# A change to a kernel

A Trainium2 kernel in raw Bass. Each change is traced through the code before it is run; then its result is given, and at the end why.

## The inputs

From the reference program:

~~~python
kernel_name = 'mk_gnn_ffn_d2_gnn_r8_c04f3a'
~~~

The reference program's inputs, by name, type and shape:

~~~text
x: float32 [1250, 768]
src: int32 [20000]
dst: int32 [20000]
L0_gnn_W0: float32 [768, 768]
L0_gnn_al0: float32 [12, 64]
L0_gnn_ar0: float32 [12, 64]
L0_gnn_b0: float32 [768]
L0_gnn_W1: float32 [768, 768]
L0_gnn_al1: float32 [12, 64]
L0_gnn_ar1: float32 [12, 64]
L0_gnn_b1: float32 [768]
L0_gnn_W2: float32 [768, 768]
L0_gnn_al2: float32 [1, 768]
L0_gnn_ar2: float32 [1, 768]
L0_gnn_b2: float32 [768]
L0_ffn_router_w: float32 [8, 768]
L0_ffn_w1: float32 [8, 256, 768]
L0_ffn_w2: float32 [8, 768, 256]
L1_gnn_W1: float32 [768, 2048]
L1_gnn_a1_src: float32 [4, 512]
L1_gnn_a1_dst: float32 [4, 512]
L1_gnn_b1: float32 [2048]
L1_gnn_W2: float32 [2048, 768]
L1_gnn_a2_src: float32 [1, 768]
L1_gnn_a2_dst: float32 [1, 768]
L1_gnn_b2: float32 [768]
L1_ffn_Wg: float32 [768, 8]
L1_ffn_W1: float32 [8, 768, 384]
L1_ffn_b1: float32 [8, 384]
L1_ffn_W2: float32 [8, 384, 768]
L1_ffn_b2: float32 [8, 768]
~~~

## The kernel

This version passes the check below. Parts that the changes do not touch are left out, as marked.

~~~python
from contextlib import ExitStack
import numpy as np
import concourse.bass as bass
from concourse import mybir
F32 = mybir.dt.float32
BF16 = mybir.dt.bfloat16
I16 = mybir.dt.int16
I32 = mybir.dt.int32
ALU = mybir.AluOpType
ACT = mybir.ActivationFunctionType
AX = mybir.AxisListType
N = 1250
P = 125
T = N // P
HALF = N // 2
HT = T // 2
E = 20000
EP = 125
PER = 4
GROUPS = E // (PER * EP)
C = 768
CK = C // 128
EX = 8
NONE = -1.0e30
TINY = 1.0e-30
EPS = 1e-5
RING = 4
YG = 3
SLOPE = 0.2
ST = 128
MAX_TILES = (2 * N) // ST + EX
MIN_TILES = -(-2 * N // ST)
LIST = 32
DECAY_STEP = 1.0 - 0.9
BAL_EPS = 0.01
ADD_AT = [3, 5, 7, 9]
ADDS, TURNS = 2 * len(ADD_AT), 2 * (T - len(ADD_AT))
def of_vector(j):
    return sum(v % T in ADD_AT for v in range(j))
def rectified(j):
    return j - of_vector(j)
def split(total, parts):
    out, at = [], 0
    for n in range(parts):
        w = -(-(total - at) // (parts - n))
        w += w % 2 if at + w < total else 0
        out.append((at, w))
        at += w
    return out
class Step:
    def __init__(self, eng, sem):
        self.eng, self.sem, self.base, self.k = eng, sem, 0, 0
    def add(self, instruction):
        instruction.then_inc(self.sem, 1)
        self.k += 1
    def wait(self):
        self.eng.wait_ge(self.sem, self.base + self.k)
    def enter(self, i, per_round):
        self.kept = self.base + self.k
        self.base, self.k, self.per = self.kept + i * per_round, 0, per_round
    def leave(self, rounds):
        assert self.k == self.per, (self.k, self.per)
        self.base, self.k = self.kept + rounds * self.per, 0
class Gat:
    def __init__(self, name, heads, width, k_tiles, prep, spill, add_z, signals, before):
        self.inner = before if before is not None and before.batched else None
        self.name, self.H, self.D, self.KT = name, heads, width, k_tiles
        self.F = heads * width
# ... lines 69 to 87 left out
        self.totals = dict(
            w_in=[16] * 2, v_in=self.vectors, scored=T, x_in=[16 * HT * (not spill and self.inner is None)] * 2, x_free=T, half_prep=T, mid=T, prepped=T, tp_ready=G * T, xt_ready=G * T,
            zp_ready=NC * T, z_ready=NC * T, ones=1, spilled=[16 * HT * spill] * 2, elt_ready=3 * told, elt_sb=3 * told, scaled=1, el_out=16 * told,
            elb_in=[16 * n for n in of_dma], r_ready=heads, rt_ready=laid, rt_sb=laid, r_out=[16 * n for n in of_dma],
# ... lines 92 to 94 left out
            er_in=[16 * n * self.batched for n in of], r2_in=[48 * heads * self.batched] * 2, z_in=[16 * n * spill for n in of_dma], e_ready=2 * T * heads, leaned=2 * T * heads * (not self.batched),
            p_ready=2 * T * heads, p_free=2 * heads, ag_ready=banks, out_done=banks, stored=[8 * banks * (heads > 1 and not self.batched)] * 2)
        self.since = {k: [0, 0] if isinstance(v, list) else 0 for k, v in self.totals.items()}
        if before is not None:
            for k in self.totals:
                had, more = before.since[k], before.totals[k]
                self.since[k] = [x + y for x, y in zip(had, more)] if isinstance(had, list) else had + more
        self.el_spread = signals["el_spread"]
        self.r_first = signals["r_first"]
# ... lines 104 to 187 left out
def graph_transformer(nc, A, out):
    ctx = ExitStack()
    with ctx:
        sems = []
        def sem(name):
            s = ctx.enter_context(nc.semaphore(name))
            sems.append(s)
            return s
        def sb(name, shape, dt=F32):
            return ctx.enter_context(nc.sbuf_tensor(name, shape, dt))
        AT = sb("edge_counts", [P, T, N], I16)
        MB = sb("no_edge_bias", [P, T, N], BF16)
# ... lines 200 to 206 left out
        ARENA = 38400
        arena = sb("arena", [128, ARENA])
        def carve(at, parts, width):
            assert at + width <= ARENA, (at, width)
            return arena[0:parts, at:at + width]
        P_AT, P_W = 0, 12500
        Z_AT, Z_W = P_AT + P_W, 10260
        S_AT = Z_AT + Z_W
        Z_END = Z_AT + T * (C + 1)
        ROWS_FROM = Z_AT + T * 12 * 65
        HEADS_AT = ROWS_FROM + 2 * N
        ACC_AT = S_AT + 2 * N + 6 * HALF
        XN_AT = ACC_AT + T * C
        KEPT_AT = Z_AT + T * 513
        MADE_AT = KEPT_AT + 304
        YG_AT = MADE_AT + 2 * 2048
        assert YG_AT + YG * 2 * C + CK * 2 * P + 384 <= ACC_AT
        Ph = [carve(P_AT + h * T * HALF, P, T * HALF).rearrange("p (s d) -> p s d", s=T) for h in range(2)]
        psum = ctx.enter_context(nc.psum_tensor("psum", [128, 8 * 512], F32))
        banks = [psum[:, i * 512:(i + 1) * 512] for i in range(8)]
        def dram(name, shape, dt=F32):
            return nc.dram_tensor(name, shape, dt, kind="Internal").ap()
# ... lines 229 to 292 left out
        for n, L in enumerate(layers):
# ... lines 294 to 371 left out
        for n, M in enumerate(moes):
# ... lines 373 to 378 left out
            def weights_at(at, u):
                M.w1s[u] = carve(at, 128, CK * M.I).rearrange("p (k i) -> p k i", k=CK)
                M.w2s[u] = carve(at + CK * M.I, 128, M.IC * C).rearrange("p (k f) -> p k f", k=M.IC)
                return at + CK * M.I + M.IC * C
# ... lines 383 to 388 left out
            at = weights_at(at + 3 * C + M.IC * ST, 0)
            assert at <= Z_AT and xt_late + 2 * CK * P <= P_AT + T * HALF
            M.acc = carve(ACC_AT, P, T * C).rearrange("p (t f) -> p t f", t=T)
            xt_at = [ACC_AT + (T - 2 + t % 2) * C if t < HT else xt_late + (t % 2) * CK * P for t in range(T)]
# ... lines 393 to 450 left out
        ge = carve(at + 2, GROUPS, T + 1)
        has = carve(at + 14, GROUPS, T)
        rng = carve(at + 24, GROUPS, 2 * T)
        red = carve(at + 44, 2 * T, 1)
        row = carve(at + 46, 1, 2 * T)
        tab_f = carve(at + 70, 1, 4 * T)
        tab = carve(at + 120, 1, 4 * T).bitcast(I32)
        at += 160
        gjunk = carve(at, GROUPS, PER * EP)
        at += PER * EP
        oh_s = [carve(at + u * HALF, EP, N // 2).bitcast(BF16) for u in range(PER)]
        at += PER * HALF
        oh_d = [carve(at + u * 64, EP, 63).bitcast(BF16)[:, 0:P] for u in range(PER)]
        at += PER * 64
        zero = carve(at, EP, 300).bitcast(BF16)
        at += 300
        a_blk = [carve(at + u * N, P, N) for u in range(2)]
        cuts = split(N, 3)
        CUT = (HALF + 1) // 2
        gs = {n: sem("graph_" + n) for n in (
            "in", "float", "et_ready", "et_sb", "ranges", "ranges_t", "zero",
            "oh", "used", "blk_ready", "blk_sb", "bias", "at_ready", "at_sb", "loops")}
        v_step = sem("vector_step")
        y_clear = sem("y_clear")
        block = ctx.enter_context(nc.Block())
        MAX_STEPS = [0, 1, 3, 4, 6, 7, 9, 10, 12, 13]
        ROWS_AT = 15
        TURN_EARLY, ROWS_EARLY = 11, 12
        NODES_AT = {3: [0], 4: [1], 5: [2, 3], 6: [4, 5], 7: [6], 8: [7], 9: [8]}
        def apart(e):
            e.nop(nofuse=True)
        def graph_sync(e):
            e.dma_start(ident[:, :], A["ident"]).then_inc(gs["in"], 16)
            e.dma_start(iota, over(A["nodes"])).then_inc(gs["in"], 16)
            e.dma_start(lim, A["group_limits"]).then_inc(gs["in"], 16)
            e.dma_start(spread[:, :], A["spread"]).then_inc(gs["in"], 16)
            for j, name in enumerate(("dst", "src")):
                e.dma_start(e_nat[j], A[name].rearrange("(j e) -> j e", j=GROUPS)).then_inc(gs["in"], 16)
        def load_projection(e, L, part):
            rows = slice(part * L.KT // 2, (part + 1) * L.KT // 2)
            e.dma_start(L.w_sb[:, rows, :], L.W.rearrange("(k p) f -> p k f", p=128)[:, rows, :]).then_inc(L.w_in[part], 16)
        def load_vectors(e, L):
            for u, r in enumerate((L.al, L.ar)):
                e.dma_start(L.al_b[u].rearrange("p h d -> p (h d)"), over(r.rearrange("h d -> (h d)"))).then_inc(L.v_in, 16)
            if L.src_bias is not None:
                e.dma_start(L.xbias, over(L.src_bias)).then_inc(L.v_in, 16)
        def load_residual(e, L, M):
            e.wait_ge(L.r_ready, L.since["r_ready"] + 1)
            e.dma_start(M.wr, M.router.rearrange("(k p) e -> p k e", p=128)).then_inc(M.c_in, 16)
            e.dma_start(M.rbias, over(M.raw_bias)).then_inc(M.c_in, 16)
            e.dma_start(M.lanes, over(A["lanes"])).then_inc(M.c_in, 16)
            e.dma_start(M.order, over(A["order"])).then_inc(M.c_in, 16)
            e.dma_start(M.steps, over(A["steps"])).then_inc(M.c_in, 16)
            e.dma_start(M.node, A["node_ids"]).then_inc(M.c_in, 16)
            e.dma_start(M.before, A["before"]).then_inc(M.c_in, 16)
            if M.bias:
                e.dma_start(M.b1, A["L1_b1"]).then_inc(M.c_in, 16)
            with e.Fori(0, HT) as i:
                for u in range(2):
                    t = 2 * i + u
                    e.wait_ge(L.out_done, L.since["out_done"] + t + 1)
                    e.dma_start(M.rawt[u], by_tile(M.res)[:, t, :]).then_inc(M.x_in[u], 16)
        def gat_sync(e, L):
            if not L.spill:
                load_vectors(e, L)
            if not L.spill and L.inner is None:
                with e.Fori(0, HT) as i:
                    for u in range(2):
                        t = 2 * i + u
                        e.wait_ge(L.x_free, L.since["x_free"] + t + 1)
                        e.dma_start(L.xin[u], by_tile(L.src)[:, t, :]).then_inc(L.x_in[u], 16)
            if L.H == 1:
                load_residual(e, L, L.moe)
                return
            e.wait_ge(L.elt_sb, L.since["elt_sb"] + 3)
            e.dma_start(el_rows[0:2 * L.H, :], L.elt[0:2 * L.H, :]).then_inc(L.el_out, 16)
            e.wait_ge(L.el_out, L.since["el_out"] + 16)
            def load_el(h, u):
                e.dma_start(L.elb[u], over(el_rows[h, :])).then_inc(L.elb_in[u], 16)
            def load_er(h, u):
                e.dma_start(L.erb[u], over(el_rows[h + L.H, :])).then_inc(L.er_in[u], 16)
            def lay_r2(h, u, i, first, more):
                e.wait_ge(L.rt_sb, L.since["rt_sb"] + h + 1)
                apart(e)
                e.dma_start(r_rows[h, :, :], L.rt[u]).then_inc(L.r_out[u], 16)
                e.wait_ge(L.r_out[u], L.since["r_out"][u] + 16 * (i + 1))
                apart(e)
                if not isinstance(i, int) or i > 0:
                    e.wait_ge(L.added, L.since["added"] + ADDS * (h - 1))
                    apart(e)
                for rows, r in ((L.rb1, 0), (L.rb2, 1)):
                    e.dma_start(rows[u], over(r_rows[h, r * T:(r + 1) * T, :].rearrange("t p -> (t p)"))).then_inc(L.rb2_in[u], 16)
                for half in range(2):
                    if not first:
                        e.wait_ge(L.t_ready, L.since["t_ready"] + TURNS * (h - 1) + TURNS // 2 * (half + 1))
                        apart(e)
                    for v in range(3):
                        e.dma_start(L.r2[half][P:P + 1, v, :],
                                    r_rows[h, T + half * HT:T + (half + 1) * HT, :].rearrange("(o t) p -> o (t p)", o=1)
                                    ).then_inc(L.r2_in[half], 16)
                    if half == 0 and more:
                        load_el(h + 2, u)
            def move_r(h, u, i):
                e.wait_ge(L.rt_sb, L.since["rt_sb"] + h)
                e.dma_start(r_rows[h, :, :], L.rt[u]).then_inc(L.r_out[u], 16)
                e.wait_ge(L.r_out[u], L.since["r_out"][u] + 16 * (i + u))
                apart(e)
                e.dma_start(L.rb[u], over(r_rows[h, :, :].rearrange("(r t) p -> r (t p)", r=2))).then_inc(L.rb_in[u], 16)
            def load_z(h, u):
                e.dma_start(L.zh[u][:, :, 0:L.D], by_tile(z_heads[h, :, :])).then_inc(L.z_in[u], 16)
            if L.batched:
                load_el(0, 0)
            load_el(1, 1)
            if L.batched:
                load_er(0, 0)
                load_er(1, 1)
                lay_r2(0, 0, 0, True, True)
                lay_r2(1, 1, 0, False, True)
                def rows_of(h, u, i, more):
                    e.wait_ge(L.relued, L.since["relued"] + TURNS * (h - 1))
                    apart(e)
                    load_er(h, u)
                    lay_r2(h, u, i, False, more)
                with e.Fori(1, L.H // 2 - 1) as i:
                    for u in range(2):
                        rows_of(2 * i + u, u, i, True)
                for u in range(2):
                    rows_of(L.H - 2 + u, u, L.H // 2 - 1, False)
                return
# ... lines 580 to 584 left out
            move_r(1, 1, 0)
            with e.Fori(1, L.H // 2) as i:
                for u in range(2):
                    h = 2 * i + u
                    e.wait_ge(L.r_ready, L.since["r_ready"] + h - 1)
                    load_el(h, u)
                    e.wait_ge(L.p_free, L.since["p_free"] + 2 * h)
                    load_z(h, u)
# ... lines 593 to 595 left out
        def span(e, M, x):
            return (e.value_load(M.span[0:1, bass.ds(x, 1)], min_val=0, max_val=MAX_TILES),
                    e.value_load(M.span[0:1, bass.ds(x + EX, 1)], min_val=0, max_val=MAX_TILES))
        def all_tiles(e, M):
            return e.value_load(M.span[0:1, 2 * EX - 1:2 * EX], min_val=1, max_val=MAX_TILES)
        def moe_sync(e, M, following):
            def load_w(x, u):
                e.dma_start(M.w1s[u], M.w1[x, :, :].rearrange("(k p) i -> p k i", p=128)).then_inc(M.w_in[u], 16)
                e.dma_start(M.w2s[u], M.w2[x, :, :].rearrange("(k p) f -> p k f", p=128)).then_inc(M.w_in[u], 16)
# ... lines 605 to 610 left out
            def store_outputs(x):
                lo, hi = span(e, M, x)
                with e.Fori(lo, hi) as g:
                    e.wait_ge(M.y_sb, g + 2)
                    apart(e)
                    e.dma_start(y_rows.rearrange("(g p) f -> p g f", p=ST)[:, g, :], M.y).then_inc(M.y_out, 16)
            with e.Fori(0, EX // 2 - 1) as i:
                for u in range(2):
                    store_outputs(2 * i + u)
# ... lines 620 to 637 left out
            for t in range(4):
                e.wait_ge(M.y_done, t + 1)
                e.dma_start(by_tile(M.dst)[:, t, :], M.acc[:, t, :]).then_inc(M.stored, 16)
                if t % 2:
                    e.wait_ge(M.stored, 16 * (t + 1))
            with e.Fori(4, T) as t:
                e.wait_ge(M.y_done, t + 1)
                e.dma_start(by_tile(M.dst)[:, t, :], M.acc[:, t, :]).then_inc(M.stored, 16)
            e.wait_ge(M.stored, 16 * T)
        def previous_stored(e, L):
            for u in range(2):
                e.wait_ge(L.stored[u], L.since["stored"][u] + L.totals["stored"][u])
        def p_is_free(e, L):
            e.wait_ge(L.p_free, L.since["p_free"] + 2 + 2 * L.H)
        def gat_to_gat(e, L, following):
            e.wait_ge(L.p_free, L.since["p_free"] + 2 + 2 * L.H - 1)
            load_projection(e, following, 0)
            if following.KT * following.F > T * HALF:
                p_is_free(e, L)
            load_projection(e, following, 1)
            if following.inner is None:
                previous_stored(e, L)
            gat_sync(e, following)
# ... lines 661 to 676 left out
        def gat_gpsimd(e, L):
            def store(h):
                for half in range(2):
                    for d in range(HT):
                        j = half * HT + d
                        e.wait_ge(L.out_done, L.since["out_done"] + 2 + T * h + j + 1)
                        e.dma_start(by_tile(L.dst)[:, j, bass.ds(h * L.D, L.D)],
                                    L.og[j % 2][:, 0:L.D]).then_inc(L.stored[j % 2], 16)
            if L.spill:
                with e.Fori(0, L.H) as h:
                    store(h)
        def moe_gpsimd(e, M):
# ... lines 689 to 697 left out
            n = all_tiles(e, M)
            with e.Fori(0, n) as g:
                e.wait_ge(M.xg_in, 16 * g + 16)
                apart(e)
# ... lines 702 to 715 left out
        def _(e):
            e.sem_inc(gs["oh"], PER * GROUPS)
            e.sem_inc(gs["used"], PER * GROUPS + PER)
            L = layers[0]
# ... lines 720 to 723 left out
            e.sem_inc(L.out_done, 2)
            with e.Fori(MIN_TILES, MAX_TILES) as g:
                e.dma_start(y_rows.rearrange("(g p) f -> p g f", p=ST)[:, g, :], A["no_outputs"]).then_inc(y_clear, 16)
            for M in moes:
# ... lines 728 to 739 left out
        def graph_tensor(e):
# ... lines 741 to 753 left out
            for b in range(T):
# ... lines 755 to 760 left out
                for c, (_, w) in enumerate(cuts):
                    e.matmul(acc[c], zero[:, 0:P], zero[:, P:P + w], start=True, stop=False)
                with e.Fori(lo, hi) as j:
                    for u in range(PER):
                        e.wait_ge(gs["oh"], PER * (before + j) + u + 1)
# ... lines 766 to 774 left out
        def graph_turn(e, b):
            e.wait_ge(gs["blk_sb"], b + 1)
            for g in range(3):
                if 3 * b + g >= 2:
                    e.wait_ge(gs["at_sb"], 3 * b + g - 1)
                bank = banks[6 + (3 * b + g) % 2]
                for s in range(4 * g, min(T, 4 * g + 4)):
                    ins = e.transpose(bank[0:P, (s % 4) * P:(s % 4 + 1) * P], a_blk[b % 2][:, s * P:(s + 1) * P],
                                      ident[0:P, 0:P])
                ins.then_inc(gs["at_ready"], 1)
        def two_ahead(e, body):
            with e.Fori(0, HT - 1) as i:
                for u in range(2):
                    body(2 * i + u, u, False)
            for t in (T - 2, T - 1):
                body(t, t % 2, True)
        def block_exponents(j):
            mid = (5 + 2 * (j % 2)) * 512
            return psum[0:P, mid - CUT:mid - CUT + HALF]
        def gat_tensor(e, L):
            G, NC = len(L.groups), len(L.chunks)
            def transposes(t, u):
                e.wait_ge(L.prepped, L.since["prepped"] + t + 1)
                for g, (k0, n) in enumerate(L.groups):
                    e.wait_ge(L.xt_ready, L.since["xt_ready"] + G * t + g + 1)
                    for k in range(n):
                        ins = e.transpose(banks[g % 2][:, k * P:(k + 1) * P],
                                          L.xin[u][:, (k0 + k) * 128:(k0 + k + 1) * 128], ident[0:P, 0:P])
                    ins.then_inc(L.tp_ready, 1)
            def project(t, u):
                e.wait_ge(L.xt_ready, L.since["xt_ready"] + 2 + G * (t + 1))
                for c, (at, w) in enumerate(L.chunks):
                    bank = banks[2 + (u * NC + c) % L.ring]
                    e.wait_ge(L.z_ready, L.since["z_ready"] + RING - L.ring + NC * t + c + 1)
                    for k in range(L.KT):
                        ins = e.matmul(bank[0:P, 0:w], L.xt[u][:, k, :], L.w_sb[:, k, at:at + w],
                                       start=(k == 0), stop=(k == L.KT - 1))
                        if c == 0 and k == 0:
                            ins.then_inc(L.x_free, 1)
                    ins.then_inc(L.zp_ready, 1)
            transposes(0, 0)
            for c in range(2):
                e.wait_ge(L.w_in[c], L.since["w_in"][c] + 16)
            def both(t, u, last):
                if not (last and u == 1):
                    transposes(t + 1, 1 - u)
                project(t, u)
            def spread_el(tiles):
                for t in tiles:
                    e.wait_ge(L.scored, L.since["scored"] + 2 + t + 1)
                    ins = e.matmul(banks[5 + t // 4][0:P, (t % 4) * P:(t % 4 + 1) * P], L.elr[:, t, 0:1].to_broadcast([P, P]),
                                   ident[0:P, 0:P], start=True, stop=True)
                ins.then_inc(L.el_spread, 1)
# ... lines 828 to 843 left out
            else:
                with e.Fori(0, HT - 2) as i:
                    for u in range(2):
                        both(2 * i + u, u, False)
# ... lines 848 to 863 left out
            def turn_r(h, u):
                e.wait_ge(L.r_ready, L.since["r_ready"] + h + 1)
                before = h if L.batched else h - 1
                if not isinstance(before, int) or before > 0:
                    e.wait_ge(L.rt_sb, L.since["rt_sb"] + before)
                e.transpose(banks[0][0:2 * T, 0:P], small[0:P, 64 + u * 2 * T:64 + (u + 1) * 2 * T], ident[0:P, 0:P]).then_inc(L.rt_ready, 1)
            def aggregate(h, u, i, last):
                if L.spill and not (isinstance(h, int) and h == 0):
                    e.wait_ge(L.z_in[u], L.since["z_in"][u] + 16 * (i + u))
                for half in range(2):
                    for d in range(HT):
                        j = half * HT + d
                        e.wait_ge(L.out_done, L.since["out_done"] + T * h + j + 1)
                        for c, (at, w) in enumerate(L.cols):
                            for s in range(T):
                                if d == 0 and c == 0:
                                    e.wait_ge(L.p_ready, L.since["p_ready"] + 4 + 2 * T * h + half * T + s + 1)
                                ins = e.matmul(banks[2 + 2 * (j % 2) + c][0:P, 0:w], Ph[half][:, s, d * P:(d + 1) * P],
                                               (L.zh[u] if L.spill else L.z)[:, s, at:at + w], start=(s == 0), stop=(s == T - 1))
                        ins.then_inc(L.ag_ready, 1)
                        if j == 1 and not last:
                            turn_r(h + 1, 1 - u)
                        if L.H == 1:
# ... lines 887 to 889 left out
            def exponents(h, j):
                half, s = j // T, j % T
                if s == 0:
                    e.wait_ge(L.r2_in[half], L.since["r2_in"][half] + 48 * (h + 1))
                e.wait_ge(L.relued, L.since["relued"] + TURNS * h + rectified(j) + 1)
                e.wait_ge(L.e_ready, L.since["e_ready"] + 2 * T * h + j + 1)
                o = block_exponents(j)
                for at, to in ((0, CUT), (CUT, HALF)):
                    ins = e.matmul(o[:, at:to], spread[:, :], L.r2[half][:, s % 3, at:to], start=True, stop=True)
                ins.then_inc(L.t_ready, 1)
            def sum_tile(h, half, d, part):
                if d == 0 and part == 0:
                    e.wait_ge(L.out_done, L.since["out_done"] + 2 * h + half + 1)
                if d == 0:
                    e.wait_ge(L.p_ready, L.since["p_ready"] + 4 + 2 * T * h + half * T + (part + 1) * HT)
                for s in range(part * HT, (part + 1) * HT):
                    ins = e.matmul(banks[2 + half][0:P, d * 65:(d + 1) * 65], Ph[half][:, s, d * P:(d + 1) * P], L.z[:, s, h, :],
                                   start=(s == 0), stop=(s == T - 1))
                if d == HT - 1 and part == 1:
                    ins.then_inc(L.ag_ready, 1)
                    e.matmul(banks[1][0:1, 0:1], ident[:, 0:1], ident[:, 0:1], start=True, stop=True).then_inc(L.p_free, 1)
            def batched_head(h, u, first, last):
                for j in range(2 * T):
                    half, s = j // T, j % T
                    if s not in ADD_AT:
                        exponents(h, j)
                    if not (first and half == 0):
                        sum_tile(h if half else h - 1, 1 - half, s // 2, s % 2)
                    if j == TURN_EARLY and not last:
                        turn_r(h + 1, 1 - u)
            if L.batched:
                turn_r(0, 0)
                batched_head(0, 0, True, False)
                batched_head(1, 1, False, False)
                with e.Fori(1, L.H // 2 - 1) as i:
                    for u in range(2):
                        batched_head(2 * i + u, u, False, False)
                batched_head(L.H - 2, 0, False, False)
                batched_head(L.H - 1, 1, False, True)
                for d in range(HT):
                    for part in range(2):
                        sum_tile(L.H - 1, 1, d, part)
                return
            spread_r(0)
            spread_r(1)
            if L.H == 1:
                aggregate(0, 0, 0, True)
                return
            aggregate(0, 0, 0, False)
            aggregate(1, 1, 0, False)
            aggregate(L.H - 2, 0, L.H // 2 - 1, False)
            aggregate(L.H - 1, 1, L.H // 2 - 1, True)
        def route_nodes(e, M, t):
            e.wait_ge(M.xt_ready, 3 + 2 * (t + 1))
            for k in range(CK):
                ins = e.matmul(banks[7][0:P, t * EX:(t + 1) * EX], M.xt[t][:, k, :], M.wr[:, k, :],
                               start=(k == 0), stop=(k == CK - 1))
            return ins
        def turn_nodes(e, M, t):
            if t == 0:
                e.wait_ge(M.c_in, 128 if M.bias else 112)
            e.wait_ge(M.prepped, t + 1)
            for g in range(2):
                e.wait_ge(M.xt_ready, 2 * t + g + 2)
                for k in range(4 * g, min(CK, 4 * g + 4)):
                    ins = e.transpose(banks[g][:, (k % 4) * P:(k % 4 + 1) * P],
                                      M.xn[t % 2][:, k * 128:(k + 1) * 128], ident[0:P, 0:P])
                ins.then_inc(M.tp_ready, 1)
            if t > 0:
                route_nodes(e, M, t - 1)
        def moe_tensor(e, M):
# ... lines 961 to 968 left out
            def transposes_of(g):
                e.wait_ge(M.xg_in, 16 * g + 16)
                apart(e)
                for k in range(CK):
                    ins = e.transpose(banks[k // 4][:, (k % 4) * ST:(k % 4 + 1) * ST], M.xg[:, k * 128:(k + 1) * 128], ident[:, :])
                ins.then_inc(M.xg_ready, 1)
# ... lines 975 to 980 left out
            def expert(x, u, i):
                e.wait_ge(M.w_in[u], 32 * (i + 1))
                lo, hi = span(e, M, x)
                with e.Fori(lo, hi) as g:
                    e.wait_ge(M.xg_sb, g + 1)
                    apart(e)
# ... lines 987 to 1000 left out
                e.matmul(banks[7][0:1, 0:1], ident[:, 0:1], ident[:, 0:1], start=True, stop=True).then_inc(M.w_free, 1)
            with e.Fori(0, EX // 2) as i:
                for u in range(2):
                    expert(2 * i + u, u, i)
# ... lines 1005 to 1009 left out
                def turn_gates(t):
                    if t >= 2:
                        e.wait_ge(M.gt_sb, t - 1)
                    e.transpose(banks[t % 2][0:EX, 0:P], M.g[6][:, t, :], ident[0:P, 0:P]).then_inc(M.gt_ready, 1)
# ... lines 1014 to 1025 left out
        def _(e):
            graph_tensor(e)
            for n in range(3):
                gat_tensor(e, layers[n])
            moe_tensor(e, moes[0])
            for n in range(3, 5):
                gat_tensor(e, layers[n])
            moe_tensor(e, moes[1])
# ... lines 1034 to 1036 left out
            def turned(b):
                for g in range(3):
                    e.wait_ge(gs["at_ready"], 3 * b + g + 1)
                    n = min(4, T - 4 * g)
                    e.activation(AT[:, 4 * g:4 * g + n, b * P:(b + 1) * P],
                                 banks[6 + (3 * b + g) % 2][0:P, 0:n * P].rearrange("p (s d) -> p s d", s=n),
                                 ACT.Copy).then_inc(gs["at_sb"], 1)
# ... lines 1044 to 1053 left out
        def gat_scalar(e, L):
            G, NC = len(L.groups), len(L.chunks)
# ... lines 1056 to 1059 left out
            def mid(t, u):
                e.wait_ge(L.half_prep, L.since["half_prep"] + t + 1)
                if L.prep == "ln":
                    e.activation(small[0:P, 16 + 4 * u + 1:16 + 4 * u + 2], small[0:P, 16 + 4 * u:16 + 4 * u + 1], ACT.Sqrt).then_inc(L.mid, 1)
                else:
                    e.activation(L.low[u], L.low[u], ACT.Exp).then_inc(L.mid, 1)
            def turned(t, u):
                for g, (k0, n) in enumerate(L.groups):
                    e.wait_ge(L.tp_ready, L.since["tp_ready"] + G * t + g + 1)
                    e.activation(L.xt[u][:, k0:k0 + n, :], banks[g % 2][:, 0:n * P].rearrange("p (k n) -> p k n", k=n),
                                 ACT.Copy).then_inc(L.xt_ready, 1)
            def keep(t, u, i):
                for c, (at, w) in enumerate(L.chunks):
                    bank = banks[2 + (u * NC + c) % L.ring]
                    e.wait_ge(L.zp_ready, L.since["zp_ready"] + NC * t + c + 1)
                    if L.spill and c == 1:
                        e.wait_ge(L.scored, L.since["scored"] + t + 1)
                    if L.spill and c == 1 and isinstance(i, int) and i == 0:
                        held = 2 * (u + 1)
                        e.wait_ge(moes[0].stored, 16 * held)
                        e.wait_ge(L.prepped, L.since["prepped"] + held)
                    if L.spill and c == 1 and not (isinstance(i, int) and i == 0):
                        e.wait_ge(L.spilled[u], L.since["spilled"][u] + 16 * i)
                    apart(e)
# ... lines 1084 to 1099 left out
            def around(i):
                for u in range(2):
                    t = 2 * i + u
                    turned(t + 1, 1 - u)
                    mid(t + 2, u)
                    keep(t, u, i)
            if L.spill:
                around(0)
            with e.Fori(1 if L.spill else 0, HT - 1) as i:
                around(i)
            turned(T - 1, 1)
# ... lines 1111 to 1124 left out
            def copy_row1(half):
                e.wait_ge(L.r_spread, L.since["r_spread"] + half + 1)
                at = half * HALF
                e.activation(L.rb[0][:, 0, at:at + 4 * P], banks[0][0:P, 0:4 * P], ACT.Copy)
                e.activation(L.rb[0][:, 0, at + 4 * P:at + HALF], banks[4 + 2 * half][0:P, 0:P], ACT.Copy).then_inc(L.row1_sb, 1)
            def first_exps():
                copy_row1(0)
                exps(0, 0, 0, range(2))
                copy_row1(1)
                exps(0, 0, 0, range(2, ROWS_AT))
                if L.H > 1:
                    rows(1, 1)
                exps(0, 0, 0, range(ROWS_AT, 2 * T))
            def rows(h, u):
                e.wait_ge(L.rt_ready, L.since["rt_ready"] + h + L.batched)
                e.activation(L.rt[u], banks[0][0:2 * T, 0:P], ACT.Copy).then_inc(L.rt_sb, 1)
            def exps(h, u, i, js):
                for j in js:
                    half, s = j // T, j % T
                    e.wait_ge(L.leaned, L.since["leaned"] + 2 * T * h + j + 1)
                    e.wait_ge(L.p_ready, L.since["p_ready"] + 2 * T * h + j + 3)
                    apart(e)
                    e.activation(L.e[j % 2], L.m[j % 2], ACT.Exp, bias=L.el2[:, s, bass.ds(h, 1)]).then_inc(L.e_ready, 1)
            def relu(h, u, i, j):
                half, s = j // T, j % T
                if s in ADD_AT:
                    return
                if j == 0:
                    e.wait_ge(L.er_in[u], L.since["er_in"][u] + 16 * (i + 1))
                apart(e)
                e.activation(L.r2[half][0:P, s % 3, :], L.erb[u][:, half * HALF:(half + 1) * HALF], ACT.Relu,
                             bias=L.el8[:, s, bass.ds(h, 1)], scale=1.0 - SLOPE).then_inc(L.relued, 1)
            def exponentials(h, j):
                half, s = j // T, j % T
                if s in ADD_AT:
                    e.wait_ge(L.added, L.since["added"] + ADDS * h + of_vector(j) + 1)
                    src = L.ex[j % 4]
                else:
                    e.wait_ge(L.t_ready, L.since["t_ready"] + TURNS * h + j - of_vector(j) + 1)
                    src = block_exponents(j)
                e.wait_ge(L.p_ready, L.since["p_ready"] + 2 * T * h + j + 1)
                apart(e)
                e.activation(L.ex[j % 4], src, ACT.Exp, bias=L.el2[:, s, bass.ds(h, 1)]).then_inc(L.e_ready, 1)
            def batched_head(h, u, i, last):
                for j in range(2 * T):
                    exponentials(h, j)
                    if j == ROWS_EARLY and not last:
                        rows(h + 1, 1 - u)
                    if j + 3 < 2 * T:
                        relu(h, u, i, j + 3)
                    elif not last:
                        relu(h + 1, 1 - u, i + u, j + 3 - 2 * T)
            if L.batched:
                relu(0, 0, 0, 0)
                relu(0, 0, 0, 1)
                relu(0, 0, 0, 2)
                rows(0, 0)
                with e.Fori(0, L.H // 2 - 1) as i:
                    for u in range(2):
                        batched_head(2 * i + u, u, i, False)
                batched_head(L.H - 2, 0, L.H // 2 - 1, False)
                batched_head(L.H - 1, 1, L.H // 2 - 1, True)
                return
            first_exps()
            if L.H == 1:
                return
            exps(1, 1, 0, range(ROWS_AT))
            rows(2, 0)
            exps(1, 1, 0, range(ROWS_AT, 2 * T))
            i = L.H // 2 - 1
            exps(L.H - 2, 0, i, range(ROWS_AT))
            rows(L.H - 1, 1)
            exps(L.H - 2, 0, i, range(ROWS_AT, 2 * T))
            exps(L.H - 1, 1, i, range(2 * T))
        def moe_scalar(e, M):
            def root(t, u):
                e.wait_ge(M.half_prep, t + 1)
                e.activation(small[0:P, 16 + 4 * u + 1:16 + 4 * u + 2], small[0:P, 16 + 4 * u:16 + 4 * u + 1], ACT.Sqrt).then_inc(M.mid, 1)
            def keep(t):
                for g in range(2):
                    n = min(4, CK - 4 * g)
                    e.wait_ge(M.tp_ready, 2 * t + g + 1)
                    e.activation(M.xt[t][:, 4 * g:4 * g + n, :],
                                 banks[g][:, 0:n * P].rearrange("p (k n) -> p k n", k=n), ACT.Copy).then_inc(M.xt_ready, 1)
                e.dma_start(by_tile(xn_rows)[:, t, :], M.xn[t % 2]).then_inc(M.xn_out[t % 2], 16)
# ... lines 1210 to 1216 left out
            def keep_rows(g):
                e.wait_ge(M.xg_ready, g + 1)
                apart(e)
                e.activation(M.xgt[:, 0:4, :], banks[0][:, 0:4 * ST].rearrange("p (k n) -> p k n", k=4), ACT.Copy)
                e.activation(M.xgt[:, 4:CK, :], banks[1][:, 0:(CK - 4) * ST].rearrange("p (k n) -> p k n", k=CK - 4),
                             ACT.Copy).then_inc(M.xg_sb, 1)
            e.wait_ge(M.placed, 1)
            keep_rows(0)
            def expert(x):
                lo, hi = span(e, M, x)
                with e.Fori(lo, hi) as g:
                    if not M.bias:
                        e.wait_ge(M.h_sb, g + 1)
# ... lines 1230 to 1240 left out
                    keep_rows(g + 1)
            with e.Fori(0, EX) as x:
                expert(x)
            if M.bias:
# ... lines 1245 to 1250 left out
        def _(e):
            graph_scalar(e)
            for n in range(3):
                gat_scalar(e, layers[n])
            moe_scalar(e, moes[0])
            for n in range(3, 5):
                gat_scalar(e, layers[n])
            moe_scalar(e, moes[1])
        def graph_vector(e, st):
# ... lines 1260 to 1299 left out
            for b in range(T):
                lo = e.value_load(tab[0:1, b:b + 1], min_val=0, max_val=GROUPS - 1)
                hi = e.value_load(tab[0:1, T + b:T + b + 1], min_val=1, max_val=GROUPS)
                before = e.value_load(tab[0:1, 2 * T + b:2 * T + b + 1], min_val=0, max_val=T * GROUPS)
                with e.Fori(lo, hi) as j:
                    for u in range(PER):
                        e.wait_ge(gs["used"], PER * (before + j) + u + 1)
# ... lines 1307 to 1313 left out
        def graph_bias(e, b):
            e.wait_ge(gs["blk_sb"], b + 1)
            e.wait_ge(gs["at_ready"], 3 * (b + 1))
            e.tensor_scalar(MB[:, b, :], a_blk[b % 2], 0.0, NONE, ALU.is_equal, ALU.mult).then_inc(gs["bias"], 1)
        def add_loops(e):
            for t in range(T):
                e.tensor_tensor(AT[:, t, t * P:(t + 1) * P], AT[:, t, t * P:(t + 1) * P], ident[0:P, 0:P], ALU.add)
                e.tensor_tensor(MB[:, t, t * P:(t + 1) * P], MB[:, t, t * P:(t + 1) * P], noti[:, :], ALU.mult).then_inc(gs["loops"], 1)
        def norm_a(e, st, x, u, done):
            apart(e)
            stats = small[0:P, 0:12].rearrange("p (a b) -> p a b", a=2)
            for a in range(2):
                st.add(e.bn_stats(stats[:, a, :], x[:, a * (C // 2):(a + 1) * (C // 2)]))
            st.wait()
            apart(e)
            st.add(e.bn_aggr(small[0:P, 24 + 2 * u:26 + 2 * u], stats))
            st.wait()
            e.tensor_scalar(small[0:P, 16 + 4 * u:16 + 4 * u + 1], small[0:P, 25 + 2 * u:26 + 2 * u], EPS, None, ALU.add).then_inc(done, 1)
        def norm_b(e, st, o, x, u, root, root_at, done):
            e.wait_ge(root, root_at)
            inv = small[0:P, 16 + 4 * u + 2:16 + 4 * u + 3]
            st.add(e.reciprocal(inv, small[0:P, 16 + 4 * u + 1:16 + 4 * u + 2]))
            st.wait()
            e.tensor_scalar(o, x, small[0:P, 24 + 2 * u:25 + 2 * u], inv, ALU.subtract, ALU.mult).then_inc(done, 1)
        def gat_vector(e, st, L):
            e.wait_ge(L.v_in, L.since["v_in"] + L.vectors)
            if L.batched or L.inner is None and not L.spill:
                e.memset(L.z_ones, 1.0).then_inc(L.ones, 1)
            def prep(t, u, i):
# ... lines 1343 to 1399 left out
            if L.batched:
                with e.Fori(0, HT - 1) as i:
                    st.enter(i, 6 + (8 if L.prep == "ln" else 2))
                    for u in range(2):
# ... lines 1404 to 1413 left out
            def max_part(g, tiles):
                e.wait_ge(L.el_spread, L.since["el_spread"] + g + 1)
                n = min(4, T - 4 * g) * P
                for t in tiles:
                    st.wait()
                    apart(e)
                    st.add(e.tensor_tensor_reduce(L.sjunk[:, 0:n], banks[5 + g][0:P, 0:n], MB[:, t, 4 * g * P:4 * g * P + n], 1.0, -3.0e38,
                                                  ALU.add, ALU.max, part[g][:, t:t + 1]))
# ... lines 1422 to 1432 left out
            def max_tile(h, u, i, t):
                if t == 0:
                    e.wait_ge(L.elb_in[u], L.since["elb_in"][u] + 16 * (i + (1 if L.batched else u)))
                st.wait()
                apart(e)
                st.add(e.tensor_tensor_reduce(L.junk, L.elb[u], MB[:, t, :], 1.0, -3.0e38, ALU.add, ALU.max, mx[:, t:t + 1]))
            def max_end(h, u):
                er = L.elr[:, :, bass.ds(L.H + h, 1)].rearrange("p t o -> p (t o)")
                r = small[0:P, 64 + u * 2 * T:64 + (u + 1) * 2 * T]
                st.wait()
                st.add(e.scalar_tensor_tensor(out=mx, in0=mx, scalar=0.5 * NONE, in1=mx, op0=ALU.is_ge, op1=ALU.mult))
                st.wait()
                st.add(e.tensor_tensor(v[0], mx, er, ALU.add))
                st.wait()
                st.add(e.scalar_tensor_tensor(out=v[1], in0=v[0], scalar=SLOPE, in1=v[0], op0=ALU.mult, op1=ALU.max))
                st.wait()
                st.add(e.tensor_tensor(r[:, 0:T], er, v[1], ALU.subtract))
                e.scalar_tensor_tensor(out=r[:, T:2 * T], in0=er, scalar=SLOPE, in1=v[1], op0=ALU.mult, op1=ALU.subtract).then_inc(L.r_ready, 1)
# ... lines 1451 to 1468 left out
            def copy_row2(half):
                e.wait_ge(L.r_spread, L.since["r_spread"] + half + 1)
                st.wait()
                at = half * HALF
                st.add(e.tensor_copy(L.rb[0][:, 1, at:at + 4 * P], banks[1][0:P, 0:4 * P]))
                st.wait()
                e.tensor_copy(L.rb[0][:, 1, at + 4 * P:at + HALF], banks[5 + 2 * half][0:P, 0:P]).then_inc(L.row2_sb, 1)
            def lean(h, u, i, j):
                half, s = j // T, j % T
                if h == 0 and s == 0:
                    e.wait_ge(L.row1_sb, L.since["row1_sb"] + half + 1)
                    e.wait_ge(L.row2_sb, L.since["row2_sb"] + half + 1)
                if h > 0 and j == 0:
                    e.wait_ge(L.rb_in[u], L.since["rb_in"][u] + 16 * (i + u))
                e.wait_ge(L.e_ready, L.since["e_ready"] + 2 * T * h + j + 1)
                cols = slice(half * HALF, (half + 1) * HALF)
                e.scalar_tensor_tensor(out=L.m[j % 2], in0=L.rb[u][:, 0, cols], scalar=L.el8[:, s, h:h + 1], in1=L.rb[u][:, 1, cols],
                                       op0=ALU.add, op1=ALU.max).then_inc(L.leaned, 1)
            def weights(h, j):
                half, s = j // T, j % T
                if s == 0:
                    e.wait_ge(L.p_free, L.since["p_free"] + 2 * h + half + 1)
                e.wait_ge(L.e_ready, L.since["e_ready"] + 2 + 2 * T * h + j + 1)
                counts = AT[:, s, half * HALF:(half + 1) * HALF]
                if L.batched:
                    e.scalar_tensor_tensor(out=Ph[half][:, s, :], in0=L.ex[j % 4], scalar=2.0, in1=counts,
                                           op0=ALU.min, op1=ALU.mult).then_inc(L.p_ready, 1)
                    return
                e.scalar_tensor_tensor(out=Ph[half][:, s, :], in0=L.e[j % 2], scalar=2.0,
                                       in1=counts, op0=ALU.min, op1=ALU.mult).then_inc(L.p_ready, 1)
            rds = [small[0:P, 110 + half * HT:110 + (half + 1) * HT] for half in range(2)]
            def finish(h, half, tiles=range(HT)):
# ... lines 1501 to 1518 left out
                for d in tiles:
                    j = half * HT + d
                    e.wait_ge(L.ag_ready, L.since["ag_ready"] + T * h + j + 1)
                    last = banks[2 + 2 * (j % 2) + 1][0:P, 0:L.cols[1][1]]
                    den = last[:, L.cols[1][1] - 1:L.cols[1][1]]
                    st.add(e.tensor_scalar(rd[:, 0:1], den, TINY if L.add_z else 1e-16, None, ALU.max if L.add_z else ALU.add))
                    st.wait()
# ... lines 1526 to 1538 left out
            def ready_nodes(j):
                M, u = L.moe, j % 2
                x = M.rawt[u]
                if j == 0:
                    e.wait_ge(M.c_in, 128 if M.bias else 112)
                e.wait_ge(M.x_in[u], 16 * (j // 2 + 1))
                st.add(e.tensor_tensor(x, x, M.rbias, ALU.add))
                st.wait()
                if L.add_z:
                    st.add(e.tensor_tensor(x, x, L.z[:, j, 0:C], ALU.add))
                    st.wait()
            def norm_nodes(j):
                M, u = L.moe, j % 2
                x = M.acc[:, j, :]
                e.wait_ge(L.out_done, L.since["out_done"] + 2 + j + 1)
                norm_a(e, st, x, u, M.half_prep)
                if 1 < j + 1 < T:
                    ready_nodes(j + 1)
                e.wait_ge(M.xt_ready, 2 * j + 1)
                e.wait_ge(M.xn_out[u], 16 * (j // 2 + 1))
                norm_b(e, st, M.xn[u], x, u, M.mid, j + 1, M.prepped)
            def add_r2(h, u, i, j):
                half, s = j // T, j % T
                if j == ADD_AT[0]:
                    e.wait_ge(L.rb2_in[u], L.since["rb2_in"][u] + 32 * (i + 1))
                e.wait_ge(L.p_ready, L.since["p_ready"] + 2 * T * h + j + 1)
                apart(e)
                cols = slice(half * HALF, (half + 1) * HALF)
                e.scalar_tensor_tensor(out=L.ex[j % 4], in0=L.rb1[u][:, cols], scalar=L.el8[:, s, bass.ds(h, 1)], in1=L.rb2[u][:, cols],
                                       op0=ALU.add, op1=ALU.max).then_inc(L.added, 1)
            def batched_head(h, u, i, first, more):
                for j in range(2 * T):
                    if first:
                        if j < T:
                            max_tile(1, 1, 0, j)
                            if j == T - 1:
                                max_end(1, 1)
                        else:
                            max_tile(2, 0, 1, j - T)
                    elif more and j % 2 == 0:
                        max_tile(h + 2, u, i + 1, j // 2)
                    if more and j == 2 * T - 1:
                        max_end(h + 2, u)
                    weights(h, j)
                    if j + 3 < 2 * T and (j + 3) % T in ADD_AT:
                        add_r2(h, u, i, j + 3)
                    if not first and j in (1, T + 1):
                        finish(h - 1, j // T)
            FIN = 3 if L.batched else 2 * HT
# ... lines 1588 to 1599 left out
            FINISH_AT = {3: [0], 7: [1], T - 1: range(2, HT)} if L.H > 1 else {3: [0], 7: [1]}
            def head(h, u, first, last, i):
                at = 0
                lean(h, u, i, 0)
                for j in range(2 * T):
                    if j + 1 < 2 * T:
                        lean(h, u, i, j + 1)
                    if first and j == 1:
                        copy_row2(1)
                    if not last and j in MAX_STEPS:
                        max_tile(h + 1, 1 - u, i + u, at)
                        at += 1
                        if at == T:
                            max_end(h + 1, 1 - u)
                    weights(h, j)
                    before, half = (h, 0) if j >= T else (None if first else h - 1, 1)
                    if before is not None and j % T in FINISH_AT:
                        finish(before, half, FINISH_AT[j % T])
                        if L.H == 1 and j % T == 3:
                            ready_nodes(1)
            if L.batched:
                batched_head(0, 0, 0, True, True)
                batched_head(1, 1, 0, False, True)
                with e.Fori(1, L.H // 2 - 1) as i:
                    st.enter(i - 1, 2 * (T + 4 + 2 * FIN))
# ... lines 1625 to 1646 left out
        def add_outputs(e, st, M, t):
            e.wait_ge(M.yg_in[t % YG], 32 * (t // YG + 1))
            a = M.acc[:, t, :]
            for k in range(2):
                ins = e.scalar_tensor_tensor(out=a, in0=M.yg[t % YG][k], scalar=M.gate[k][:, t:t + 1], in1=a, op0=ALU.mult, op1=ALU.add)
                if k == 0:
                    st.add(ins)
                    st.wait()
            ins.then_inc(M.y_done, 1)
# ... lines 1656 to 1659 left out
            def step(ins):
                st.add(ins)
                st.wait()
# ... lines 1663 to 1672 left out
            def pick(p, taken):
                step(e.tensor_reduce(col[0], p, AX.X, ALU.max))
                step(e.tensor_tensor(g[2], p, wide(col[0]), ALU.is_equal))
                step(e.tensor_tensor(g[2], g[2], order, ALU.mult))
                step(e.tensor_reduce(col[1], g[2], AX.X, ALU.max))
                step(e.tensor_tensor(taken, order, wide(col[1]), ALU.is_equal))
# ... lines 1679 to 1759 left out
        def _(e):
            st = Step(e, v_step)
            graph_vector(e, st)
            e.wait_ge(gs["at_sb"], 3 * T)
            e.wait_ge(gs["bias"], T)
            for n in range(3):
                gat_vector(e, st, layers[n])
            moe_vector(e, st, moes[0])
            e.wait_ge(gs["loops"], T)
            for n in range(3, 5):
                gat_vector(e, st, layers[n])
            moe_vector(e, st, moes[1])
_KEEP = ["x", "src", "dst", "L0_gnn_W0", "L0_gnn_al0", "L0_gnn_ar0", "L0_gnn_b0", "L0_gnn_W1", "L0_gnn_al1",
# ... lines 1773 to 1775 left out
def kernel(**inputs):
# ... lines 1777 to 1790 left out
    a["node_ids"] = np.ascontiguousarray(np.tile(np.arange(N).reshape(T, P).T, (1, 2))).astype(np.float32)
# ... lines 1792 to 1794 left out
    aps = {n: nc.dram_tensor(f"in_{n}", v.shape, mybir.dt.from_np(v.dtype), kind="ExternalInput").ap() for n, v in a.items()}
    out = nc.dram_tensor("out_x", (N, C), F32, kind="ExternalOutput").ap()
# ... lines 1797 to 1800 left out
~~~

## The check

Each version is built for the chip and then run in the instruction-level simulator with its race detector on. The run must end, and the outputs must be finite and agree with the reference within bounds. A version can fail by a data race, a semaphore race, a deadlock, NaN or inf, wrong values, a read of memory that it has not written, or a refusal by the build. The simulator fills memory that was never written with NaN and refuses most reads of bytes that still belong to an earlier tile.

## Change 1, to the kernel above

~~~diff
--- before.py
+++ after.py
@@ -475,7 +475,8 @@
         block = ctx.enter_context(nc.Block())
         MAX_STEPS = [0, 1, 3, 4, 6, 7, 9, 10, 12, 13]
         ROWS_AT = 15
-        TURN_EARLY, ROWS_EARLY = 11, 12
+        TURN_EARLY, ROWS_EARLY = 4, 5
+        TURN_FIRST, ROWS_FIRST = 11, 12
         NODES_AT = {3: [0], 4: [1], 5: [2, 3], 6: [4, 5], 7: [6], 8: [7], 9: [8]}
         def apart(e):
             e.nop(nofuse=True)
@@ -533,6 +534,8 @@
                 e.wait_ge(L.rt_sb, L.since["rt_sb"] + h + 1)
                 apart(e)
                 e.dma_start(r_rows[h, :, :], L.rt[u]).then_inc(L.r_out[u], 16)
+                if more:
+                    load_el(h + 2, u)
                 e.wait_ge(L.r_out[u], L.since["r_out"][u] + 16 * (i + 1))
                 apart(e)
                 if not isinstance(i, int) or i > 0:
@@ -548,8 +551,6 @@
                         e.dma_start(L.r2[half][P:P + 1, v, :],
                                     r_rows[h, T + half * HT:T + (half + 1) * HT, :].rearrange("(o t) p -> o (t p)", o=1)
                                     ).then_inc(L.r2_in[half], 16)
-                    if half == 0 and more:
-                        load_el(h + 2, u)
             def move_r(h, u, i):
                 e.wait_ge(L.rt_sb, L.since["rt_sb"] + h)
                 e.dma_start(r_rows[h, :, :], L.rt[u]).then_inc(L.r_out[u], 16)
@@ -915,7 +916,7 @@
                         exponents(h, j)
                     if not (first and half == 0):
                         sum_tile(h if half else h - 1, 1 - half, s // 2, s % 2)
-                    if j == TURN_EARLY and not last:
+                    if j == (TURN_FIRST if first else TURN_EARLY) and not last:
                         turn_r(h + 1, 1 - u)
             if L.batched:
                 turn_r(0, 0)
@@ -1168,7 +1169,7 @@
             def batched_head(h, u, i, last):
                 for j in range(2 * T):
                     exponentials(h, j)
-                    if j == ROWS_EARLY and not last:
+                    if j == (ROWS_FIRST if isinstance(h, int) and h == 0 else ROWS_EARLY) and not last:
                         rows(h + 1, 1 - u)
                     if j + 3 < 2 * T:
                         relu(h, u, i, j + 3)
@@ -1179,7 +1180,9 @@
                 relu(0, 0, 0, 1)
                 relu(0, 0, 0, 2)
                 rows(0, 0)
-                with e.Fori(0, L.H // 2 - 1) as i:
+                batched_head(0, 0, 0, False)
+                batched_head(1, 1, 0, False)
+                with e.Fori(1, L.H // 2 - 1) as i:
                     for u in range(2):
                         batched_head(2 * i + u, u, i, False)
                 batched_head(L.H - 2, 0, L.H // 2 - 1, False)
~~~

### Trace

1. The hunks, in order.
 - Constants: `TURN_EARLY, ROWS_EARLY` go from 11, 12 to 4, 5; new `TURN_FIRST, ROWS_FIRST = 11, 12`.
 - `lay_r2`: `load_el(h + 2, u)` (writes `L.elb[u]`, increments `elb_in[u]`) moves to just behind the `r_rows` store, before the `r_out` wait; its old place between the two `r2` halves is removed.
 - Tensor `batched_head`: `turn_r(h + 1, 1 - u)` (reads `small` columns, writes bank 0, increments `rt_ready`) runs at j = 11 in the first head, else at j = 4.
 - Scalar `batched_head`: `rows(h + 1, 1 - u)` (bank 0 to `L.rt`, increments `rt_sb`) runs at j = 12 for int h = 0, else at j = 5.
 - Scalar loop: heads 0 and 1 peeled, `Fori` from 1.

2. Do the two engines agree on which head is the first? Tensor calls `batched_head(0, 0, True, False)` only for head 0, so the turn is at 11 there; head 1 has `first=False`, so 4. Scalar tests `isinstance(h, int) and h == 0`: head 0 is now an int, giving 12; head 1 gives 5; loop heads are expressions, giving 5; H-2 is an int but not 0, giving 5; H-1 has `last`. Each head but the last gets one turn and one row copy, in step.

3. Does the peel keep counts? With u = 0, i = 0 the tail calls `relu(1, 1, 0, ..)`; with u = 1, i = 0 it calls `relu(2, 0, 1, ..)`, which waits `er_in[0]` at 16·2, the second load of slot 0. The loop then starts at i = 1 with h = 2, as on tensor and vector. All waits use absolute h, so no `Step` base is involved. `bass.ds(0, 1)` with an int is already used by `relu(0, 0, 0, 0)`. Same trips in total.

4. Is r ready when the early turn asks? `turn_r(h + 1)` waits `r_ready` ≥ h + 2. Vector, head 0: `max_end(1, 1)` at j = 9, `max_end(2, 0)` at j = 19; head h ≥ 1 makes `max_end(h + 2, u)` at j = 19. So tensor head 1, j = 4 needs count 3, given at vector head 0, j = 19. Middle head 5 needs 7, `max_end(6)` from head 4. Head H-2 needs H, `max_end(H - 1)` from head H-3. Could tensor block vector there? At j = 1 of head h, `sum_tile(h - 1, 1, 0, 1)` already waits `p_ready` at 4 + 20(h-1) + 10 + 10, the last weight of head h-1, and vector issues `max_end` before that `weights`. The j = 4 wait adds nothing new. In head 0 the count 2 comes at j = 9, hence 11 is kept; with 4 tensor would have waited on vector's j = 9. Closed.

5. Can scalar hang at j = 5 on `rt_ready` ≥ h + 2? Tensor must reach the turn at j = 4. Its `exponents(h, 4)` needs the rectified tile 4, issued by scalar at j = 1, and an `e_ready` count running two steps behind by the banks' reuse (the initial increments are left out). j = 3 is in `ADD_AT`, so tensor skips its exponents. `exponentials(h, 5)` on scalar waits `added`, from `add_r2(h, .., 5)` at vector j = 2, after `weights(h, 2)`. Scalar has already given the exponentials that this needs. The sums at tensor j = 0..4 need `p_ready` of head h-1 and `out_done` at 2(h-1) + 2; with two initial increments, of which `sem_inc(L.out_done, 2)` for layer 0 is visible, this is `finish(h - 2, 1)` at vector head h-1, j = 11. All earlier work; no cycle.

6. Is bank 0 safe? `turn_r` waits `rt_sb` ≥ h for the previous copy. Copy of head h+1 waits `rt_ready`. Exponents lie at centres 2560 and 3584 with `CUT` = 313: banks 4 to 7. Sums use 2 and 3, the dummy matmul bank 1. The Trainium skill states that engines collide by bank and quadrant; nothing else visible in a batched head touches bank 0.

7. Does `rows(h + 1)` overwrite `L.rt[1 - u]` while the store of head h-1 reads it? In `lay_r2(h - 1)` sync waits `r_out[1 - u]` before the `r2` loads. Tensor `exponents(h - 1, 0)` waits `r2_in[0]` ≥ 48h, and scalar waits that head's `t_ready`. So the store has landed a whole head before. Example: `rows(2)` in head 1 follows the store of head 0, covered by `exponents(0, 0)`. Closed.

8. Does vector overwrite `small` under the turn? Slot 1-u is next written by `max_end(h + 3)` at head h+1, j = 19. Weights of head h+1 depend on exponents that tensor issues behind this turn, and now the read is earlier still. Closed.

9. `load_el(h + 2, u)` now follows only `rt_sb` ≥ h + 1. Is anyone still reading `elb[u]` as head h? `rt_sb` count h+1 means `rows(h)`, hence `turn_r(h)`, hence `r_ready` h+1, incremented by the end of `max_end(h)` whose `st.wait()` follows all ten `max_tile` reads. No reader remains. The previous load on `elb_in[u]` was awaited by `max_tile` at t = 0, so two increments never overlap: `load_el(2, 0)` brings 32, awaited by `max_tile(2, 0, 1, 0)`; `load_el(3, 1)` brings `elb_in[1]` to 32, awaited in head 1 by 16·(1 + 1). The DMA increments its own semaphore, not `r_out`, so the store's wait is unaffected. The Trainium skill requires the full 16, and every wait is a full count.

10. Sync now runs ahead earlier. Can the row loads land too soon? `rb1[u]`, `rb2[u]`: `e.wait_ge(L.added, .. ADDS * (h - 1))` covers the reads of heads up to h-2, the slot's last user; head 1 uses a fresh slot and `rows(1)` stays at 12. `rb2_in` for h-2 was awaited by `add_r2` before those adds. `r2[half]` row P: `t_ready` at 12(h-1) + 6 and + 12 covers head h-1's half; scalar writes only partitions 0:P. `erb[u]`: the `relued` wait at 12(h-1) stands in front. The removed place carried no wait of its own. Closed.

11. Sync progress: `rows_of(h)` waits `relued` for heads up to h-2, then `rt_sb` h+1 at head h-1, j = 5; the `r2` waits need only head h-1's turns. `load_el(h + 2)` is issued during head h-1, before vector needs it at head h. The final heads have `more` False, so no row beyond H is read.

12. Weighing: no fault was found. The riskiest new access is the earlier write of `elb[u]`, closed by `e.wait_ge(L.rt_sb, ..h + 1)` through `max_end`; next the earlier write of `L.rt`, closed by the `r_out` wait and `r2_in`. Left-out parts of `finish` and the initial increments remain a small uncertainty. The forecast is that the version passes.

Verdict before the run: it passes the check (chance of passing: 92 in 100).

### Result

The version passed the check. It also gave the right result on a Trainium2 chip.

## Why change 1 passed

A near version deadlocked:

~~~text
DeadlockException: Deadlock detected!
simulate(): machine quiescent with 7 timeline(s) still parked — deadlock:
  Core 0: ACT waits for PE, PE waits for DVE, DVE waits for ACT.
  The program has branches, so an instruction said to be still to come may never run.
  Core 0: ACT is stuck at I-8846 (Activation, kernel.py:1140): rt_ready (Sem138) is 1 and must be >= 2. PE I-2548 (Matmult, kernel.py:869) would add 1, but comes 1 instruction after I-2547, where PE is stuck; 13 more instructions would add to it.
[cut]
~~~

From that version to this one:

~~~diff
--- before.py
+++ after.py
@@ -477,4 +477,5 @@
         ROWS_AT = 15
         TURN_EARLY, ROWS_EARLY = 4, 5
+        TURN_FIRST, ROWS_FIRST = 11, 12
         NODES_AT = {3: [0], 4: [1], 5: [2, 3], 6: [4, 5], 7: [6], 8: [7], 9: [8]}
         def apart(e):
@@ -916,5 +917,5 @@
                     if not (first and half == 0):
                         sum_tile(h if half else h - 1, 1 - half, s // 2, s % 2)
-                    if j == TURN_EARLY and not last:
+                    if j == (TURN_FIRST if first else TURN_EARLY) and not last:
                         turn_r(h + 1, 1 - u)
             if L.batched:
@@ -1169,5 +1170,5 @@
                 for j in range(2 * T):
                     exponentials(h, j)
-                    if j == ROWS_EARLY and not last:
+                    if j == (ROWS_FIRST if isinstance(h, int) and h == 0 else ROWS_EARLY) and not last:
                         rows(h + 1, 1 - u)
                     if j + 3 < 2 * T:
@@ -1180,5 +1181,7 @@
                 relu(0, 0, 0, 2)
                 rows(0, 0)
-                with e.Fori(0, L.H // 2 - 1) as i:
+                batched_head(0, 0, 0, False)
+                batched_head(1, 1, 0, False)
+                with e.Fori(1, L.H // 2 - 1) as i:
                     for u in range(2):
                         batched_head(2 * i + u, u, i, False)
~~~

Head 0 is where the earlier turn could most easily have broken. `turn_r(1)` waits for `r_ready` of 2, and the vector engine gives that count in `max_end(1, 1)`, issued only at j = 9 of its first head, behind `weights(0, 8)`. Every later head finds its count given one head before.

The lines that keep it right are `TURN_FIRST, ROWS_FIRST = 11, 12`, the choice in both `batched_head` functions, and the peel, which makes `h == 0` testable on the scalar engine. At 11 and 12 the vector engine's j = 9 needs nothing behind the turn.

The near version used 4 and 5 in head 0 too. Its message has ACT waiting for `rt_ready` of 2, which is `rows(1, 1)`'s `h + L.batched`, while it stands at 1 from `turn_r(0, 0)`. PE is parked one instruction before the transpose and waits for DVE; the only count from the vector engine that `turn_r` awaits is `r_ready`. ACT has issued exponentials 0 to 5. With two starting counts, which the printed lines do not show, `e_ready` is 8, and `weights(0, 6)` needs 9. The vector engine is therefore likely parked there, short of j = 9: the printed cycle of ACT, PE and DVE. The rule comes from the code's wait counts; the message confirms the cycle.

The trace in hindsight. The forecast was right. Steps 2 and 4 decided it: the engines agree on head 0, and the count of 2 comes at j = 9, "hence 11 is kept". Step 4 stopped at tensor waiting on the vector engine; the near run shows that the wait closes through ACT into a cycle. Step 12 ranked `elb[u]` as riskiest and left this out.

Recounted and holding: `r_ready` h + 2, `p_ready` 4 + 20(h-1) + 20, `elb_in` 32, `r2_in` 48h, and 12 turns a head. Steps 5 and 12 rested on left-out starting counts. The run settles that doubt, and the chip result agrees.

To carry over. When a cross-engine handoff is moved earlier in a software-pipelined loop, trace the first head separately: find the step at which the producer gives the awaited count, and check that the producer can reach that step without work queued behind the consumer's wait.
